# A change to a kernel

A Trainium2 kernel in Tile. Each change is traced through the code before it is run; then its result is given, and at the end why.

## The kernel

This version passes the check below. Parts that the changes do not touch are left out, as marked.

~~~python
from contextlib import ExitStack
import concourse.bass as bass
import concourse.tile as tile
from concourse import mybir
from concourse.masks import make_identity
from concourse._compat import with_exitstack
F32 = mybir.dt.float32
U32 = mybir.dt.uint32
AF = mybir.ActivationFunctionType
ALU = mybir.AluOpType
AX = mybir.AxisListType
PSUM = bass.MemoryType.PSUM
DRAM = bass.MemoryType.DRAM
P = 128
EPS = 1e-5
BLK = 16
def _layernorm(nc, small, src, dst, mhalf):
    st = small.tile([P, 6], F32, tag="st", name="st")
    nc.vector.bn_stats(st, src)
    mv = small.tile([P, 2], F32, tag="mv", name="mv")
    nc.vector.bn_aggr(mv, st)
    ve = small.tile([P, 1], F32, tag="ve", name="ve")
    nc.vector.tensor_scalar(ve, mv[:, 1:2], EPS, None, ALU.add)
    rstd = small.tile([P, 1], F32, tag="rstd", name="rstd")
    nc.gpsimd.tensor_tensor(rstd, ve, mhalf, ALU.pow)
    nc.vector.tensor_scalar(dst, src, mv[:, 0:1], rstd, ALU.subtract, ALU.mult)
def _clamp_gate(nc, pool, out, src, mul):
    sgn = pool.tile([P, src.shape[-1]], F32, tag="sgn", name="sgn")
    nc.vector.tensor_scalar(sgn, src, 0.0, 2.0 * mul, ALU.is_ge, ALU.mult)
    mag = pool.tile([P, src.shape[-1]], F32, tag="mag", name="mag")
    nc.scalar.activation(mag, src, AF.Abs)
    nc.vector.tensor_scalar(mag, mag, 0.25, None, ALU.max)
    nc.vector.scalar_tensor_tensor(out, sgn, mul, mag, ALU.subtract, ALU.mult)
def _fp4_steps(nc, work, small, src, dst, n, slope0, first):
    nb = n // BLK
    blocks = lambda t: t.rearrange("p (b k) -> p b k", k=BLK)
    spread = lambda t: t.unsqueeze(2).to_broadcast([P, nb, BLK])
    magic = float(2**21 + 1)
    t = {}
    def scales():
        am = small.tile([P, nb], F32, tag="am", name="am")
        nc.vector.tensor_reduce(am, blocks(src), AX.X, ALU.max, apply_absolute_value=True)
        sc = t["sc"] = small.tile([P, nb], F32, tag="sc", name="sc")
        nc.vector.tensor_scalar(sc, am, 1.0 / 6.0, 1e-12, ALU.mult, ALU.max)
        rs = small.tile([P, nb], F32, tag="rs", name="rs")
        nc.vector.reciprocal(rs, sc)
        xn = t["xn"] = work.tile([P, n], F32, tag="xn", name="xn")
        first.tensor_tensor(blocks(xn), blocks(src), spread(rs), ALU.mult)
    def leads():
        a = t["a"] = work.tile([P, n], F32, tag="a", name="a")
        nc.scalar.activation(a, t["xn"], AF.Abs)
        e = t["e"] = work.tile([P, n], F32, tag="e", name="e")
        nc.scalar.activation(e, a, AF.Identity, bias=slope0, scale=2.2)
    def rounds():
        a, e, xn = t.pop("a"), t.pop("e"), t["xn"]
        nc.vector.scalar_tensor_tensor(e, a, 2.0, e, ALU.add, ALU.max)
        nc.vector.tensor_scalar(e.bitcast(U32), e.bitcast(U32), 0xFFE00000, None, ALU.bitwise_and)
        nc.vector.scalar_tensor_tensor(xn, e, magic, xn, ALU.mult, ALU.add)
        nc.vector.scalar_tensor_tensor(xn, e, -magic, xn, ALU.mult, ALU.add)
    def values():
        xn = t.pop("xn")
        to = xn if dst is None else dst
        nc.gpsimd.tensor_tensor(blocks(to), blocks(xn), spread(t.pop("sc")), ALU.mult)
        return to
    return scales, leads, rounds, values
def _fp4(*args):
    for step in _fp4_steps(*args):
        step()
# ... lines 69 to 87 left out
):
    nc = tc.nc
    L, DM = x.shape
    DI = w_outT.shape[0]
    FF = w_gate.shape[0]
    NS = a_log.shape[2]
    RK = w_dtT.shape[0]
    NK = DM // P
    ND = DI // P
    NF = FF // P
    T = 512
    NJ = T // P
    NC = L // T
    NH = 4
    DH = ND // NH
    GN = 2
    NG = NS // GN
    glob = ctx.enter_context(tc.tile_pool(name="glob", bufs=1))
    dram = ctx.enter_context(tc.tile_pool(name="dram", bufs=1, space=DRAM))
    small = ctx.enter_context(tc.tile_pool(name="small", bufs=4))
    ident = glob.tile([P, P], F32, tag="ident", name="ident")
    make_identity(nc, ident)
    mhalf = glob.tile([P, 1], F32, tag="mhalf", name="mhalf")
    nc.gpsimd.memset(mhalf, -0.5)
    slope0 = glob.tile([P, 1], F32, tag="slope0", name="slope0")
    nc.gpsimd.memset(slope0, -1.72)
    sc = glob.tile([P, NK], F32, tag="silu_c", name="silu_c")
    x1 = [dram.tile([T, DM], F32, tag=f"x1_{k}", name=f"x1_{k}") for k in range(NC)]
    wqs = {
        key: dram.tile([P, a, b], F32, tag=f"wq_{key}", name=f"wq_{key}")
        for key, a, b in (("g", NK, FF), ("u", NK, FF), ("d", NF, DM))
    }
    rows = dram.tile([2, DM], F32, tag="rows", name="rows")
    with ExitStack() as ma:
        wp = ma.enter_context(tc.tile_pool(name="wa", bufs=1))
        xp = ma.enter_context(tc.tile_pool(name="xp", bufs=3))
        xcp = ma.enter_context(tc.tile_pool(name="xcp", bufs=2 * ND + 4))
        zp = ma.enter_context(tc.tile_pool(name="zp", bufs=2))
        w_o = wp.tile([P, ND, DM], F32, tag="w_o", name="w_o")
        cw = wp.tile([P, ND, 4], F32, tag="cw", name="cw")
        bdt = wp.tile([P, ND], F32, tag="bdt", name="bdt")
        dsk = wp.tile([P, ND], F32, tag="dsk", name="dsk")
        na = wp.tile([P, ND, NS], F32, tag="na", name="na")
        state = wp.tile([P, ND, NS], F32, tag="state", name="state")
        tail = wp.tile([P, ND, 3], F32, tag="tail", name="tail")
        sa = wp.tile([P, NK], F32, tag="sa", name="sa")
        ca1 = wp.tile([P, NK], F32, tag="ca1", name="ca1")
        wi = ma.enter_context(tc.tile_pool(name="wi", bufs=1))
        w_in = wi.tile([P, NK, 2 * DI], F32, tag="w_in", name="w_in")
        w_xp = wi.tile([P, ND, RK + 2 * NS], F32, tag="w_xp", name="w_xp")
        w_dt = wi.tile([RK, DI], F32, tag="w_dt", name="w_dt")
        s1 = ma.enter_context(tc.tile_pool(name="s1", bufs=1))
        s2 = ma.enter_context(tc.tile_pool(name="s2", bufs=2))
        scr = ma.enter_context(tc.tile_pool(name="scr", bufs=2, space=DRAM))
        SLOT_S = NG * DH
        SLOT_C = NH * SLOT_S
        NSLOT = NC * SLOT_C
        hT, xcs, bcd, dbcs, deltas, dus, zs, ys, bct, xts, pend = ({} for _ in range(11))
        events = {}
        BEGIN, GAP, END = range(3)
        def at(slot, moment, fn, *args):
            events.setdefault((slot, moment), []).append((fn, args))
        def run(slot, moment):
            for fn, args in events.pop((slot, moment), ()):
                fn(*args)
        pools = {}
        def mm_tile(name):
            return pools["mm"].tile([P, T], F32, tag="mm", name=name)
        def cv_tile(name):
            return pools["cv"].tile([P, T], F32, tag="cv", name=name)
        def load_x(k, j, key):
            xt = xp.tile([P, DM], F32, tag="x", name=f"x{key}_{k}_{j}")
            nc.sync.dma_start(xt, x[k * T + j * P : k * T + (j + 1) * P, :])
            xts[key, k, j] = xt
        def norm(k, j):
            xt = xts["n", k, j]
            st = small.tile([P, 6], F32, tag="st", name="st")
            nc.vector.bn_stats(st, xt)
            mv = small.tile([P, 2], F32, tag="mv", name="mv")
            nc.vector.bn_aggr(mv, st)
            ve = small.tile([P, 1], F32, tag="ve", name="ve")
            nc.vector.tensor_scalar(ve, mv[:, 1:2], EPS, None, ALU.add)
            rstd = small.tile([P, 1], F32, tag="rstd", name="rstd")
            nc.gpsimd.tensor_tensor(rstd, ve, mhalf, ALU.pow)
            pend["mv", k, j] = mv, rstd
        def norm_x(k, j):
            xt = xts.pop(("n", k, j))
            mv, rstd = pend.pop(("mv", k, j))
            off = small.tile([P, 1], F32, tag="off", name="off")
            nc.vector.tensor_scalar(off, mv[:, 0:1], rstd, -1.0, ALU.mult, ALU.mult)
            xh = s1.tile([P, DM], F32, tag="xh", name=f"xh_{k}_{j}")
            nc.scalar.activation(xh, xt, AF.Identity, bias=off, scale=rstd)
            pend["xh", k, j] = xh
        def norm_t(k, j):
            if j == 0:
                hT[k] = s2.tile([P, NK, T], F32, tag="hT", name=f"hT_{k}")
            xh = pend.pop(("xh", k, j))
            pt = cv_tile(f"pt_{k}_{j}")
            for f in range(NK):
                nc.tensor.transpose(pt[:, f * P : (f + 1) * P], xh[:, f * P : (f + 1) * P], ident)
            pend["pt", k, j] = pt
        def norm_out(k, j):
            pt = pend.pop(("pt", k, j))
            for f in range(NK):
                nc.scalar.activation(
                    hT[k][:, f, j * P : (j + 1) * P], pt[:, f * P : (f + 1) * P],
                    AF.Identity, bias=sa[:, f : f + 1], scale=ca1[:, f : f + 1],
                )
        def in_proj(k, o, ps):
            for f in range(NK):
                nc.tensor.matmul(
                    ps, lhsT=w_in[:, f, o : o + P], rhs=hT[k][:, f, :],
                    start=(f == 0), stop=(f == NK - 1),
                )
        def conv_mm(k, d):
            v = cv_tile(f"cv_{k}_{d}")
            in_proj(k, d * P, v)
            pend["v", k, d] = v
        def conv_diag(k, d):
            taps = s1.tile([P, 4, P], F32, tag="taps", name=f"taps_{k}_{d}")
            for i in range(4):
                nc.scalar.activation(taps[:, i, :], ident, AF.Copy, scale=cw[:, d, i : i + 1])
            pend["taps", k, d] = taps
        def conv_raw(k, d):
            v = pend["v", k, d]
            raw = s2.tile([P, T + 3], F32, tag="raw", name=f"raw_{k}_{d}")
            nc.gpsimd.tensor_copy(raw[:, 0:3], tail[:, d, :])
            nc.scalar.activation(raw[:, 3 : T + 3], v, AF.Copy)
            nc.gpsimd.tensor_copy(tail[:, d, :], raw[:, T : T + 3])
            pend["raw", k, d] = raw
        def conv_taps(k, d):
            v, raw, taps = pend["v", k, d], pend["raw", k, d], pend.pop(("taps", k, d))
            for i in range(4):
                nc.tensor.matmul(
                    v, lhsT=taps[:, i, :], rhs=raw[:, i : i + T], start=(i == 0), stop=(i == 3)
                )
        def conv_act(k, d):
            nc.scalar.activation(pend["raw", k, d][:, 0:T], pend["v", k, d], AF.Tanh)
        def conv_out(k, d):
            v, raw = pend.pop(("v", k, d)), pend.pop(("raw", k, d))
            xc = xcp.tile([P, T], F32, tag="xc", name=f"xc_{k}_{d}")
            nc.vector.scalar_tensor_tensor(xc, raw[:, 0:T], 1.0, v, ALU.add, ALU.mult)
            xcs[k, d] = xc
        def x_proj(k, half):
            if half == 0:
                pend["pb", k] = mm_tile(f"pb_{k}")
            pb = pend["pb", k]
            for d in range(half * (ND // 2), (half + 1) * (ND // 2)):
                nc.tensor.matmul(
                    pb[: RK + 2 * NS, :], lhsT=w_xp[:, d, :], rhs=xcs[k, d],
                    start=(d == 0), stop=(d == ND - 1),
                )
        def x_proj_out(k):
            pb = pend.pop(("pb", k))
            dbc = s1.tile([RK + 2 * NS, T], F32, tag="dbc", name=f"dbc_{k}")
            nc.scalar.activation(dbc, pb[: RK + 2 * NS, :], AF.Copy)
            bc = scr.tile([2 * NS, T], F32, tag="bc", name=f"bc_{k}")
            nc.sync.dma_start(bc, dbc[RK:, :])
            dbcs[k], bcd[k] = dbc, bc
        def prep_mm(k, h):
            for i in range(DH):
                d = h * DH + i
                pd = mm_tile(f"pd_{k}_{d}") if i % 2 else cv_tile(f"pd_{k}_{d}")
                nc.tensor.matmul(
                    pd, lhsT=w_dt[:, d * P : (d + 1) * P], rhs=dbcs[k][:RK, :], start=True, stop=True
                )
                pend["pd", k, d] = pd
        def prep(k, h):
            delta = s2.tile([P, DH, T], F32, tag="delta", name=f"delta_{k}_{h}")
            for i in range(DH):
                d = h * DH + i
                nc.scalar.activation(
                    delta[:, i, :], pend.pop(("pd", k, d)), AF.Softplus, bias=bdt[:, d : d + 1]
                )
            deltas[k, h] = delta
        def make_du(k, h, i):
            du = pools["du"].tile([P, T], F32, tag="du", name=f"du_{k}_{h}_{i}")
            nc.gpsimd.tensor_tensor(du, deltas[k, h][:, i, :], xcs[k, h * DH + i], ALU.mult)
            dus[k, h, i] = du
        def z_mm(k, h, j):
            pz = mm_tile(f"pz_{k}_{h}_{j}").rearrange("p (b n) -> p b n", b=2)
            o = DI + h * DH * P
            for b in range(2):
                t0 = (j + b) * P
                for f in range(NK):
                    nc.tensor.matmul(
                        pz[:, b, :], lhsT=hT[k][:, f, t0 : t0 + P], rhs=w_in[:, f, o : o + DH * P],
                        start=(b == 0 and f == 0), stop=(f == NK - 1), skip_group_check=True,
                    )
            pend["z", k, h, j] = pz
        def z_act(k, h, j):
            if j == 0:
                zs[k, h] = zp.tile([P, NJ, DH * P], F32, tag="z", name=f"z_{k}_{h}")
            nc.scalar.activation(zs[k, h][:, j : j + 2, :], pend["z", k, h, j], AF.Tanh, scale=0.5)
        def z_out(k, h, j):
            z = zs[k, h][:, j : j + 2, :]
            nc.vector.scalar_tensor_tensor(z, z, 1.0, pend.pop(("z", k, h, j)), ALU.add, ALU.mult)
        def skip_act(k, d):
            dx = s1.tile([P, T], F32, tag="dx", name=f"dx_{k}_{d}")
            nc.scalar.activation(dx, xcs[k, d], AF.Copy, scale=dsk[:, d : d + 1])
            pend["dx", k, d] = dx
        def add_y(k, h, i, src, start, stop):
            y = ys[k, h]
            for j in range(NJ):
                nc.tensor.matmul(
                    y[:, j, i * P : (i + 1) * P], lhsT=src[:, j * P : (j + 1) * P], rhs=ident,
                    start=start and j % 2 == 0, stop=stop, is_transpose=True, skip_group_check=True,
                )
        def skip(k, d):
            h, i = divmod(d, DH)
            add_y(k, h, i, pend.pop(("dx", k, d)), False, False)
        def gate(k, h, j):
            z = zs[k, h][:, j : j + 2, :]
            nc.vector.tensor_tensor(z, z, ys[k, h][:, j : j + 2, :], ALU.mult)
        def gate_t(k, h, i):
            pg = mm_tile(f"pgt_{k}_{h}_{i}")
            for j in range(NJ):
                nc.tensor.transpose(
                    pg[:, j * P : (j + 1) * P], zs[k, h][:, j, i * P : (i + 1) * P], ident
                )
            pend["pg", k, h, i] = pg
        def gate_out(k, h, i):
            nc.scalar.activation(xcs[k, h * DH + i], pend.pop(("pg", k, h, i)), AF.Copy)
        def out_mm(k, j, half):
            if half == 0:
                pend["po", k, j] = mm_tile(f"po_{k}_{j}")
            for d in range(half * (ND // 2), (half + 1) * (ND // 2)):
                nc.tensor.matmul(
                    pend["po", k, j], lhsT=xcs[k, d][:, j * P : (j + 1) * P], rhs=w_o[:, d, :],
                    start=(d == 0), stop=(d == ND - 1),
                )
        def out_add(k, j):
            xt = xts.pop(("r", k, j))
            nc.vector.tensor_tensor(xt, xt, pend.pop(("po", k, j)), ALU.add)
            nc.sync.dma_start(x1[k][j * P : (j + 1) * P, :], xt)
        def where(slot):
            k, r = divmod(slot, SLOT_C)
            h, r = divmod(r, SLOT_S)
            g, i = divmod(r, DH)
            return k, h, g, i
        def load_bc(n):
            k, h, g, _ = where(n * DH)
            for b, pool in enumerate((pools["b"], pools["c"])):
                t = pool.tile([P, GN, T], F32, tag="bc", name=f"bc{b}_{n}")
                src = bcd[k][b * NS + g * GN : b * NS + (g + 1) * GN, :]
                nc.sync.dma_start(t, src.partition_broadcast(P))
                bct[n, b] = t
        def make_db(slot):
            k, h, g, i = where(slot)
            db = pools["db"].tile([P, GN, T], F32, tag="db", name=f"db_{slot}")
            nc.gpsimd.tensor_tensor(
                db, bct[slot // DH, 0], dus[k, h, i].unsqueeze(1).to_broadcast([P, GN, T]), ALU.mult
            )
            pend["db", slot] = db
        def make_da(slot, q):
            k, h, g, i = where(slot)
            d, n = h * DH + i, g * GN + q
            da = pools["da"].tile([P, T], F32, tag="da", name=f"da_{slot}_{q}")
            nc.scalar.activation(da, deltas[k, h][:, i, :], AF.Exp, scale=na[:, d, n : n + 1])
            pend["da", slot, q] = da
        def add_up(slot, hc):
            k, h, g, i = where(slot)
            if g == 0 and i == 0:
                ys[k, h] = pools["y"].tile([P, NJ, DH * P], F32, tag="y", name=f"y_{k}_{h}")
            for q in range(GN):
                add_y(k, h, i, hc[:, q, :], g == 0 and i == 0 and q == 0, g == NG - 1 and q == GN - 1)
        def unit(slot):
# ... lines 355 to 358 left out
            to = pools["h"].tile([P, GN, T], F32, tag="hp", name=f"hp_{slot}") if far else hs
# ... lines 360 to 370 left out
            for q in range(1, GN):
                if slot + 1 < NSLOT:
                    make_da(slot + 1, q)
            run(slot, GAP)
            if slot + 2 < NSLOT:
                make_db(slot + 2)
            c_rows = bct[slot // DH, 1]
            if far:
                nc.gpsimd.tensor_tensor(to, to, c_rows, ALU.mult)
                at(slot + 2, BEGIN, add_up, slot, to)
            else:
                nc.vector.tensor_copy(carry, hs[:, :, T - 1])
                hc = pools["h"].tile([P, GN, T], F32, tag="hc", name=f"hc_{slot}")
                nc.vector.tensor_tensor(hc, hs, c_rows, ALU.mult)
                if g == 0 and i == 0:
                    at(slot + 1, BEGIN, add_up, slot, hc)
                else:
                    add_up(slot, hc)
            if i == DH - 1:
                del bct[slot // DH, 0], bct[slot // DH, 1]
            run(slot, END)
        for k in range(NC):
            b, e, n = (k - 1) * SLOT_C, k * SLOT_C, (k + 1) * SLOT_C
            for m, o in enumerate((-3, -1, 15, 21, 37, 43, 45, 47)):
                h, j = divmod(m, 2)
                at(e + o, BEGIN, z_mm, k, h, 2 * j)
                at(e + o + 1, GAP, z_act, k, h, 2 * j)
                at(e + o + 1, END, z_out, k, h, 2 * j)
            for j, o in enumerate((-10, -8, -4, -2)) if k else ():
                at(b + o - 7, BEGIN, load_x, k, j, "n")
                at(b + o - 3, GAP, norm, k, j)
                at(b + o - 2, GAP, norm_x, k, j)
                at(b + o, BEGIN, norm_t, k, j)
                at(b + o + 1, GAP, norm_out, k, j)
            for d in range(ND) if k else ():
                o = b + 6 * d + d // 2 * 2
                at(o, BEGIN, conv_mm, k, d)
                at(o + 1, GAP, conv_raw, k, d)
                at(o + 1, GAP, conv_diag, k, d)
                at(o + 3, BEGIN, conv_taps, k, d)
                at(o + 4, GAP, conv_act, k, d)
                at(o + 5, GAP, conv_out, k, d)
            if k:
                at(b + 54, BEGIN, x_proj, k, 0)
                at(b + 55, BEGIN, x_proj, k, 1)
                at(b + 56, GAP, x_proj_out, k)
            for h, o in enumerate((-6, 12, 26, 40)):
                at(e + o, BEGIN, prep_mm, k, h)
                at(e + o + 1, GAP, prep, k, h)
                r = e + h * SLOT_S
                for i in range(DH):
                    at(e + o + 2 + i, GAP, make_du, k, h, i)
                    at(r + 2 + 4 * i, GAP, skip_act, k, h * DH + i)
                    at(r + 4 + 4 * i, BEGIN, skip, k, h * DH + i)
                r += SLOT_S
                for j in range(0, NJ, 2):
                    at(r, END if j else GAP, gate, k, h, j)
                for i in range(DH):
                    at(r + 1 + 2 * i, BEGIN, gate_t, k, h, i)
                    at(r + 2 + 2 * i, GAP, gate_out, k, h, i)
            for j, o in enumerate((5, 8, 23, 29)):
                at(n + (o - 3 if k < NC - 1 or j == NJ - 1 else j - 4), BEGIN, load_x, k, j, "r")
                at(n + o, BEGIN, out_mm, k, j, 0)
                at(n + o + 1, BEGIN, out_mm, k, j, 1)
                at(n + o + 2, END, out_add, k, j)
        order = ma.enter_context(ExitStack())
        order.enter_context(tc.manual_schedule())
        with tc.tile_pool(name="modp", bufs=1, side="right") as mp, tc.tile_pool(
            name="rawp", bufs=4, side="right"
        ) as rp, tc.tile_pool(name="qp", bufs=2, side="right") as qp, tc.tile_pool(
            name="xnp", bufs=3, side="right"
        ) as xnp, tc.tile_pool(name="qsm", bufs=3, side="right") as qsm, tc.tile_pool(
            name="p1", bufs=1, space=PSUM
        ) as p1, tc.tile_pool(name="p2", bufs=2, space=PSUM) as p2, tc.tile_pool(
            name="p3", bufs=3, space=PSUM
        ) as p3:
            pools.update(mm=p2, cv=p3)
            halves = {}
            def on(h, fn, *args):
                halves.setdefault(h, []).append((fn, args))
            class Work:
                @staticmethod
                def tile(shape, dtype, tag, name):
                    full = (xnp if tag == "xn" else qp).tile([P, 2 * DM], dtype, tag=tag, name=name)
                    return full[:, : shape[1]]
            cc = mp.tile([P, NK], F32, tag="cc", name="cc")
            nc.sync.dma_start(cc, c)
            items = []
            for key, src in (("g", w_gate), ("u", w_up)):
                for r in range(0, NF, 2):
                    items.append((key, src, r, min(2, NF - r)))
            for r in range(NK):
                for o in range(0, NF, 8):
                    items.append(("d", r, o, min(8, NF - o)))
            state_of = {}
            def fetch(m):
                if m >= len(items):
                    return
                key, *what = items[m]
                raw = rp.tile([P, 2 * DM], F32, tag="raw", name=f"wraw_{m}")
                if key == "d":
                    r, o, nb = what
                    raw = raw[:, : nb * P]
                    nc.sync.dma_start(raw, w_down[r * P : (r + 1) * P, o * P : (o + nb) * P])
                else:
                    src, r, nr = what
                    raw = raw[:, : nr * DM]
                    nc.sync.dma_start(
                        raw.rearrange("p (b n) -> p b n", b=nr),
                        src[r * P : (r + nr) * P, :].rearrange("(b p) n -> p b n", p=P),
                    )
                state_of[m] = _fp4_steps(
                    nc, Work, qsm, raw, None, raw.shape[1], slope0, nc.gpsimd
                )
            def step(m, n):
                state_of[m, n] = state_of[m][n]()
            def turn(m):
                q = state_of.pop((m, 3))
                state_of[m, "pt"] = pts = []
                for b0 in range(0, q.shape[1] // P, 4):
                    nb = min(4, q.shape[1] // P - b0)
                    pt = p2.tile([P, 4, P], F32, tag="pt", name=f"pt_{m}_{b0}")
                    for b in range(nb):
                        nc.tensor.transpose(pt[:, b, :], q[:, (b0 + b) * P : (b0 + b + 1) * P], ident)
                    pts.append((b0, nb, pt))
            def keep(m):
                key, *what = items[m]
                for b0, nb, pt in state_of.pop((m, "pt")):
                    wt = qp.tile([P, NK, P], F32, tag="wt", name=f"wt_{m}_{b0}")
                    if key == "d":
                        r, o, _ = what
                        nc.vector.tensor_tensor(
                            wt[:, :nb, :], pt[:, :nb, :],
                            gates["b"][:, r * P : (r + 1) * P].unsqueeze(1).to_broadcast([P, nb, P]),
                            ALU.mult,
                        )
                        nc.sync.dma_start(
                            wqs["d"][:, o + b0 : o + b0 + nb, r * P : (r + 1) * P], wt[:, :nb, :]
                        )
                    else:
                        r = what[1] + b0 // NK
                        nc.scalar.activation(wt, pt, AF.Copy)
                        nc.sync.dma_start(wqs[key][:, :, r * P : (r + 1) * P], wt)
            gates = {}
            def mod_fetch(idx):
                state_of["mod", idx] = wms = []
                for b in range(2):
                    wm = rp.tile([P, 2, DM], F32, tag="raw", name=f"wm_{idx}_{b}")
                    nc.sync.dma_start(
                        wm,
                        wmod[b * 2 * P : (b + 1) * 2 * P, idx * DM : (idx + 1) * DM].rearrange(
                            "(k p) n -> p k n", p=P
                        ),
                    )
                    wms.append(wm)
            def mod_mm(idx):
                wms = state_of.pop(("mod", idx))
                gates[idx] = ps = mm_tile(f"mod_{idx}")
                for k in range(NK):
                    nc.tensor.matmul(
                        ps, lhsT=scb[:, k, :], rhs=wms[k // 2][:, k % 2, :],
                        start=(k == 0), stop=(k == NK - 1),
                    )
            def mod_row(idx):
                row = mp.tile([1, DM], F32, tag="row", name=f"row{idx}")
                nc.vector.tensor_scalar(row, gates.pop(idx)[0:1, :], float(idx - 3), None, ALU.add)
                nc.sync.dma_start(rows[idx - 3 : idx - 2, :], row)
            def mod_gate(idx, key, mul):
                gates[key] = mp.tile([P, DM], F32, tag="gate", name=f"gate_{key}")
                _clamp_gate(nc, mp, gates[key], gates.pop(idx), mul)
            def gate_wo(d):
                nc.gpsimd.tensor_tensor(w_o[:, d, :], w_o[:, d, :], gates["a"], ALU.mult)
            wm = [w_o[:, idx * NK : (idx + 1) * NK, :] for idx in range(2)]
            def shift_scale(idx):
                pc = p1.tile([P, NK], F32, tag="pc", name=f"pc_{idx}")
                for f in range(NK):
                    for k in range(NK):
                        nc.tensor.matmul(
                            pc[:, f : f + 1], lhsT=wm[idx][:, k, f * P : (f + 1) * P],
                            rhs=sc[:, k : k + 1], start=(k == 0), stop=(k == NK - 1),
                        )
                if idx == 0:
                    nc.vector.tensor_copy(sa, pc)
                else:
                    nc.vector.tensor_scalar(ca1, pc, 1.0, None, ALU.add)
            def load_wm(idx):
                nc.sync.dma_start(
                    wm[idx], wmod[:, idx * DM : (idx + 1) * DM].rearrange("(k p) n -> p k n", p=P)
                )
            def load_wo():
                nc.sync.dma_start(w_o, w_outT.rearrange("(k p) n -> p k n", p=P))
            def load_rest():
                nc.sync.dma_start(w_xp, w_xpT.rearrange("(k p) n -> p k n", p=P))
                nc.sync.dma_start(w_dt, w_dtT)
                nc.sync.dma_start(bdt, b_dt)
                nc.sync.dma_start(dsk, d_skip)
            def load_z():
                nc.sync.dma_start(
                    w_in[:, :, DI:], w_inT[:, DI:].rearrange("(k p) n -> p k n", p=P)
                )
            def neg_a():
                nc.vector.tensor_scalar(cw, cw, 0.5, None, ALU.mult)
                nc.scalar.activation(na, na, AF.Exp)
                nc.vector.tensor_scalar(na, na, -1.0, None, ALU.mult)
            load_x(0, 0, "n")
            load_wm(0)
            load_wm(1)
            load_x(0, 1, "n")
            load_x(0, 2, "n")
            fetch(0)
            nc.sync.dma_start(w_in[:, :, :DI], w_inT[:, :DI].rearrange("(k p) n -> p k n", p=P))
            nc.sync.dma_start(cw, w_conv)
            fetch(1)
            nc.sync.dma_start(na, a_log)
            fetch(2)
            th = mp.tile([P, NK], F32, tag="th", name="th")
            nc.scalar.activation(th, cc, AF.Tanh, scale=0.5)
            nc.vector.tensor_scalar(cc, cc, 0.5, None, ALU.mult)
            nc.vector.scalar_tensor_tensor(sc, th, 1.0, cc, ALU.add, ALU.mult)
            nc.gpsimd.memset(state, 0.0)
            nc.gpsimd.memset(tail, 0.0)
# ... lines 592 to 594 left out
            scb = mp.tile([P, NK, P], F32, tag="scb", name="scb")
            nc.vector.tensor_copy(scb, sc.unsqueeze(2).to_broadcast([P, NK, P]))
            NI = len(items)
            for m in range(NI):
                on(2 * m, fetch, m + 3)
# ... lines 600 to 605 left out
            for j in range(1, NJ):
                on(j - 1, norm, 0, j)
                on(j - 1, norm_x, 0, j)
                on(j - 1, norm_t, 0, j) if j < NJ - 1 else on(6, norm_t, 0, j)
            on(0, load_x, 0, NJ - 1, "n")
            on(0, shift_scale, 0)
            on(1, shift_scale, 1)
            for j in range(NJ):
                on(5 if j < NJ - 1 else 6, norm_out, 0, j)
            on(4, neg_a)
            on(8, load_rest)
            on(7, load_wo)
            on(14, load_z)
            for d in range(ND):
                h = 7 + 3 * d
# ... lines 621 to 626 left out
            on(7 + 3 * ND - 3, x_proj, 0, 0)
            on(7 + 3 * ND + 2, x_proj, 0, 1)
            on(7 + 3 * ND + 2, x_proj_out, 0)
            for h, idx in ((12, 2), (18, 5), (24, 3), (28, 4)):
                on(h - 3, mod_fetch, idx)
                on(h, mod_mm, idx)
                if idx in (3, 4):
                    on(h + 1, mod_row, idx)
            on(13, mod_gate, 2, "a", 0.5)
            for d in range(ND):
                on(15 + d, gate_wo, d)
            on(24, mod_gate, 5, "b", 1.0)
            for h in range(max(halves) + 1):
                for fn, args in halves.pop(h, ()):
                    fn(*args)
        own = dict(reuse_waits="tile")
        with ExitStack() as sa_:
            for name, bufs in (("du", 2 * DH), ("b", 3), ("c", 3), ("db", 3), ("h", 2)):
                pools[name] = sa_.enter_context(
                    tc.tile_pool(name=f"{name}p", bufs=bufs, side="right", **own)
                )
            for name, bufs in (("mm", 1), ("y", 1), ("cv", 1)):
                pools[name] = ma.enter_context(
                    tc.tile_pool(name=f"p{name}", bufs=bufs, space=PSUM, **own)
                )
            pools["da"] = sa_.enter_context(tc.tile_pool(name="pda", bufs=GN, space=PSUM, **own))
            ph = sa_.enter_context(tc.tile_pool(name="ph", bufs=1, space=PSUM, **own))
            hs = ph.tile([P, GN, T], F32, tag="hs", name="hs")
            first, last = min(events)[0], max(events)[0]
            for slot in range(first, NSLOT):
                run(slot, BEGIN)
                if slot == -2:
                    load_bc(0)
# ... lines 660 to 665 left out
                if slot >= 0:
                    if slot % DH == 0 and slot // DH + 2 < NSLOT // DH:
                        load_bc(slot // DH + 2)
                    unit(slot)
                else:
                    run(slot, GAP)
                    run(slot, END)
        order.close()
        wq = ctx.enter_context(tc.tile_pool(name="wq", bufs=1, side="right", **own))
        wg = wq.tile([P, NK, FF], F32, tag="wg", name="wg")
        wu = wq.tile([P, NK, FF], F32, tag="wu", name="wu")
        sb = wq.tile([P, DM], F32, tag="sb", name="sb")
        cb1 = wq.tile([P, DM], F32, tag="cb1", name="cb1")
        NCH = [(o, min(512, FF - o)) for o in range(0, FF, 512)]
        nc.sync.dma_start(sb, rows[0:1, :].partition_broadcast(P))
        nc.sync.dma_start(cb1, rows[1:2, :].partition_broadcast(P))
        for o, w in NCH:
            for t, key in ((wg, "g"), (wu, "u")):
                nc.sync.dma_start(t[:, :, o : o + w], wqs[key][:, :, o : o + w])
        for slot in range(NSLOT, last + 1):
            for moment in (BEGIN, GAP, END):
                run(slot, moment)
    with ExitStack() as fa:
        wq2 = fa.enter_context(tc.tile_pool(name="wq2", bufs=1, **own))
        wd = wq2.tile([P, NF, DM], F32, tag="wd", name="wd")
        nc.sync.dma_start(wd, wqs["d"])
        wide = fa.enter_context(tc.tile_pool(name="wide", bufs=2, **own))
        work = fa.enter_context(tc.tile_pool(name="fwork", bufs=2, **own))
        fsm = fa.enter_context(tc.tile_pool(name="fsm", bufs=3, **own))
        io = fa.enter_context(tc.tile_pool(name="fio", bufs=3, **own))
        pdn = fa.enter_context(tc.tile_pool(name="pdn", bufs=2, space=PSUM, **own))
        pgu = fa.enter_context(tc.tile_pool(name="pgu", bufs=2, space=PSUM, **own))
        ptp = fa.enter_context(tc.tile_pool(name="ptp", bufs=2, space=PSUM, **own))
        def transposed(src, nblk, put):
            for b0 in range(0, nblk, 4):
                nb = min(4, nblk - b0)
                pt = ptp.tile([P, 4, P], F32, tag="mm", name="pt")
                for b in range(nb):
                    nc.tensor.transpose(pt[:, b, :], src[:, (b0 + b) * P : (b0 + b + 1) * P], ident)
                put(b0, nb, pt)
        NT = L // P
        def head(t):
            xt = io.tile([P, DM], F32, tag="x1", name=f"x1_{t}")
            nc.sync.dma_start(xt, x1[t // NJ][t % NJ * P : (t % NJ + 1) * P, :])
            h2 = work.tile([P, DM], F32, tag="h2", name=f"h2_{t}")
            _layernorm(nc, small, xt, h2, mhalf)
            nc.gpsimd.tensor_tensor(h2, h2, cb1, ALU.mult)
            nc.gpsimd.tensor_tensor(h2, h2, sb, ALU.add)
            q = work.tile([P, DM], F32, tag="xq", name=f"xq_{t}")
            _fp4(nc, work, fsm, h2, q, DM, slope0, nc.vector)
            return xt, q
        def up(t, q):
            qT = work.tile([P, NK, P], F32, tag="xqT", name=f"xqT_{t}")
            transposed(q, NK, lambda b0, nb, pt: nc.scalar.activation(
                qT[:, b0 : b0 + nb, :], pt[:, :nb, :], AF.Copy))
            hb = wide.tile([P, FF], F32, tag="h", name=f"h_{t}")
            for o, w in NCH:
                pg = pgu.tile([P, 512], F32, tag="pg", name=f"pg_{t}_{o}")
                pu = pgu.tile([P, 512], F32, tag="pu", name=f"pu_{t}_{o}")
                for ps, wt in ((pg, wg), (pu, wu)):
                    for k in range(NK):
                        nc.tensor.matmul(
                            ps[:, :w], lhsT=qT[:, k, :], rhs=wt[:, k, o : o + w],
                            start=(k == 0), stop=(k == NK - 1),
                        )
                g = wide.tile([P, 512], F32, tag="g", name=f"g_{t}_{o}")
                nc.scalar.activation(g[:, :w], pg[:, :w], AF.Silu)
                nc.vector.tensor_tensor(hb[:, o : o + w], g[:, :w], pu[:, :w], ALU.mult)
            hq = wide.tile([P, FF], F32, tag="q", name=f"hq_{t}")
            _fp4(nc, work, fsm, hb, hq, FF, slope0, nc.vector)
            return hq
        def down(t, xt, hq):
            hT = wide.tile([P, NF, P], F32, tag="hqT", name=f"hqT_{t}")
            transposed(hq, NF, lambda b0, nb, pt: nc.scalar.activation(
                hT[:, b0 : b0 + nb, :], pt[:, :nb, :], AF.Copy))
            po = pdn.tile([P, DM], F32, tag="po", name=f"po2_{t}")
            for f in range(NF):
                nc.tensor.matmul(
                    po, lhsT=hT[:, f, :], rhs=wd[:, f, :], start=(f == 0), stop=(f == NF - 1)
                )
            nc.vector.tensor_tensor(xt, xt, po, ALU.add)
            nc.sync.dma_start(out[t * P : (t + 1) * P, :], xt)
        nxt, pend = head(0), None
        for t in range(NT):
            xt, q = nxt
# ... lines 751 to 753 left out
            if pend is not None:
# ... lines 755 to 757 left out
def kernel(**inputs):
# ... lines 759 to 762 left out
    from concourse.bass_utils import run_bass_kernel_spmd as _run
    a = {k[3:]: _np.asarray(v) for k, v in inputs.items()}
    x = a["attn_x"]
    cols = lambda v: v.reshape((-1, 128) + v.shape[1:]).swapaxes(0, 1)
    laid = {
        "x": x[0],
# ... lines 769 to 777 left out
        "w_up": a["ffn_w_up"],
        "w_down": a["ffn_w_down"],
        "c": cols(a["c"][0]),
        "wmod": a["wmod"],
# ... lines 782 to 784 left out
    for name, v in laid.items():
        v = _np.ascontiguousarray(v)
        arrays[f"in_{name}_dram"] = v
        args.append(nc.dram_tensor(f"in_{name}_dram", v.shape, _mybir.dt.from_np(v.dtype), kind="ExternalInput").ap())
    args.append(nc.dram_tensor("out_0_dram", laid["x"].shape, _mybir.dt.from_np(_np.dtype("float32")), kind="ExternalOutput").ap())
# ... lines 790 to 794 left out
~~~

## The check

Each version is built for the chip and then run in the instruction-level simulator with its race detector on. The run must end, and the outputs must be finite and agree with the reference within bounds. A version can fail by a data race, a semaphore race, a deadlock, NaN or inf, wrong values, a read of memory that it has not written, or a refusal by the build. The simulator fills memory that was never written with NaN and refuses most reads of bytes that still belong to an earlier tile. Tile gives a tile its slot at its first write; tiles of one tag take their slots in the order in which the code first writes them, while other ready work may be reordered; a deadlock over slots is found when the kernel is built.

## Change 1, to the kernel above

~~~diff
--- before.py
+++ after.py
@@ -115,9 +115,9 @@
     x1 = [dram.tile([T, DM], F32, tag=f"x1_{k}", name=f"x1_{k}") for k in range(NC)]
     wqs = {
         key: dram.tile([P, a, b], F32, tag=f"wq_{key}", name=f"wq_{key}")
-        for key, a, b in (("g", NK, FF), ("u", NK, FF), ("d", NF, DM))
+        for key, a, b in (("g", NK, FF), ("u", NK, FF))
     }
-    rows = dram.tile([2, DM], F32, tag="rows", name="rows")
+    rows = dram.tile([3, DM], F32, tag="rows", name="rows")
     with ExitStack() as ma:
         wp = ma.enter_context(tc.tile_pool(name="wa", bufs=1))
         xp = ma.enter_context(tc.tile_pool(name="xp", bufs=3))
@@ -151,6 +151,9 @@
             for fn, args in events.pop((slot, moment), ()):
                 fn(*args)
         pools = {}
+        def run_all(slot):
+            for moment in (BEGIN, GAP, END):
+                run(slot, moment)
         def mm_tile(name):
             return pools["mm"].tile([P, T], F32, tag="mm", name=name)
         def cv_tile(name):
@@ -396,7 +399,7 @@
                 at(e + o, BEGIN, z_mm, k, h, 2 * j)
                 at(e + o + 1, GAP, z_act, k, h, 2 * j)
                 at(e + o + 1, END, z_out, k, h, 2 * j)
-            for j, o in enumerate((-10, -8, -4, -2)) if k else ():
+            for j, o in enumerate((-14, -12, -10, -8) if k == 1 else (-10, -8, -4, -2)) if k else ():
                 at(b + o - 7, BEGIN, load_x, k, j, "n")
                 at(b + o - 3, GAP, norm, k, j)
                 at(b + o - 2, GAP, norm_x, k, j)
@@ -459,26 +462,16 @@
             for key, src in (("g", w_gate), ("u", w_up)):
                 for r in range(0, NF, 2):
                     items.append((key, src, r, min(2, NF - r)))
-            for r in range(NK):
-                for o in range(0, NF, 8):
-                    items.append(("d", r, o, min(8, NF - o)))
             state_of = {}
             def fetch(m):
                 if m >= len(items):
                     return
-                key, *what = items[m]
-                raw = rp.tile([P, 2 * DM], F32, tag="raw", name=f"wraw_{m}")
-                if key == "d":
-                    r, o, nb = what
-                    raw = raw[:, : nb * P]
-                    nc.sync.dma_start(raw, w_down[r * P : (r + 1) * P, o * P : (o + nb) * P])
-                else:
-                    src, r, nr = what
-                    raw = raw[:, : nr * DM]
-                    nc.sync.dma_start(
-                        raw.rearrange("p (b n) -> p b n", b=nr),
-                        src[r * P : (r + nr) * P, :].rearrange("(b p) n -> p b n", p=P),
-                    )
+                _, src, r, nr = items[m]
+                raw = rp.tile([P, 2 * DM], F32, tag="raw", name=f"wraw_{m}")[:, : nr * DM]
+                nc.sync.dma_start(
+                    raw.rearrange("p (b n) -> p b n", b=nr),
+                    src[r * P : (r + nr) * P, :].rearrange("(b p) n -> p b n", p=P),
+                )
                 state_of[m] = _fp4_steps(
                     nc, Work, qsm, raw, None, raw.shape[1], slope0, nc.gpsimd
                 )
@@ -487,30 +480,18 @@
             def turn(m):
                 q = state_of.pop((m, 3))
                 state_of[m, "pt"] = pts = []
-                for b0 in range(0, q.shape[1] // P, 4):
-                    nb = min(4, q.shape[1] // P - b0)
-                    pt = p2.tile([P, 4, P], F32, tag="pt", name=f"pt_{m}_{b0}")
-                    for b in range(nb):
-                        nc.tensor.transpose(pt[:, b, :], q[:, (b0 + b) * P : (b0 + b + 1) * P], ident)
-                    pts.append((b0, nb, pt))
+                for b in range(items[m][3]):
+                    pt = p2.tile([P, NK, P], F32, tag="pt", name=f"pt_{m}_{b}")
+                    for f in range(NK):
+                        o = b * DM + f * P
+                        nc.tensor.transpose(pt[:, f, :], q[:, o : o + P], ident)
+                    pts.append(pt)
             def keep(m):
-                key, *what = items[m]
-                for b0, nb, pt in state_of.pop((m, "pt")):
-                    wt = qp.tile([P, NK, P], F32, tag="wt", name=f"wt_{m}_{b0}")
-                    if key == "d":
-                        r, o, _ = what
-                        nc.vector.tensor_tensor(
-                            wt[:, :nb, :], pt[:, :nb, :],
-                            gates["b"][:, r * P : (r + 1) * P].unsqueeze(1).to_broadcast([P, nb, P]),
-                            ALU.mult,
-                        )
-                        nc.sync.dma_start(
-                            wqs["d"][:, o + b0 : o + b0 + nb, r * P : (r + 1) * P], wt[:, :nb, :]
-                        )
-                    else:
-                        r = what[1] + b0 // NK
-                        nc.scalar.activation(wt, pt, AF.Copy)
-                        nc.sync.dma_start(wqs[key][:, :, r * P : (r + 1) * P], wt)
+                key, _, r, _ = items[m]
+                for b, pt in enumerate(state_of.pop((m, "pt"))):
+                    wt = qp.tile([P, NK, P], F32, tag="wt", name=f"wt_{m}_{b}")
+                    nc.scalar.activation(wt, pt, AF.Copy)
+                    nc.sync.dma_start(wqs[key][:, :, (r + b) * P : (r + b + 1) * P], wt)
             gates = {}
             def mod_fetch(idx):
                 state_of["mod", idx] = wms = []
@@ -535,24 +516,26 @@
                 row = mp.tile([1, DM], F32, tag="row", name=f"row{idx}")
                 nc.vector.tensor_scalar(row, gates.pop(idx)[0:1, :], float(idx - 3), None, ALU.add)
                 nc.sync.dma_start(rows[idx - 3 : idx - 2, :], row)
+            def gate_row():
+                nc.sync.dma_start(rows[2:3, :], gates["b"][0:1, :])
             def mod_gate(idx, key, mul):
                 gates[key] = mp.tile([P, DM], F32, tag="gate", name=f"gate_{key}")
                 _clamp_gate(nc, mp, gates[key], gates.pop(idx), mul)
             def gate_wo(d):
                 nc.gpsimd.tensor_tensor(w_o[:, d, :], w_o[:, d, :], gates["a"], ALU.mult)
             wm = [w_o[:, idx * NK : (idx + 1) * NK, :] for idx in range(2)]
+            pc2 = p1.tile([P, 2, NK], F32, tag="pc", name="pc")
             def shift_scale(idx):
-                pc = p1.tile([P, NK], F32, tag="pc", name=f"pc_{idx}")
+                pc = pc2[:, idx, :]
                 for f in range(NK):
                     for k in range(NK):
                         nc.tensor.matmul(
                             pc[:, f : f + 1], lhsT=wm[idx][:, k, f * P : (f + 1) * P],
                             rhs=sc[:, k : k + 1], start=(k == 0), stop=(k == NK - 1),
                         )
-                if idx == 0:
-                    nc.vector.tensor_copy(sa, pc)
-                else:
-                    nc.vector.tensor_scalar(ca1, pc, 1.0, None, ALU.add)
+            def shift_scale_out():
+                nc.vector.tensor_copy(sa, pc2[:, 0, :])
+                nc.vector.tensor_scalar(ca1, pc2[:, 1, :], 1.0, None, ALU.add)
             def load_wm(idx):
                 nc.sync.dma_start(
                     wm[idx], wmod[:, idx * DM : (idx + 1) * DM].rearrange("(k p) n -> p k n", p=P)
@@ -610,32 +593,36 @@
             on(0, load_x, 0, NJ - 1, "n")
             on(0, shift_scale, 0)
             on(1, shift_scale, 1)
+            on(4, neg_a)
+            on(4, shift_scale_out)
             for j in range(NJ):
                 on(5 if j < NJ - 1 else 6, norm_out, 0, j)
-            on(4, neg_a)
+            on(7, load_wo)
             on(8, load_rest)
-            on(7, load_wo)
-            on(14, load_z)
+            on(11, load_z)
             for d in range(ND):
-                h = 7 + 3 * d
+                h = 7 + 5 * d // 2
                 on(h, conv_mm, 0, d)
                 on(h + 1, conv_raw, 0, d)
                 on(h + 1, conv_diag, 0, d)
                 on(h + 2, conv_taps, 0, d)
                 on(h + 3, conv_act, 0, d)
                 on(h + 4, conv_out, 0, d)
-            on(7 + 3 * ND - 3, x_proj, 0, 0)
-            on(7 + 3 * ND + 2, x_proj, 0, 1)
-            on(7 + 3 * ND + 2, x_proj_out, 0)
-            for h, idx in ((12, 2), (18, 5), (24, 3), (28, 4)):
-                on(h - 3, mod_fetch, idx)
+            on(20, x_proj, 0, 0)
+            on(29, x_proj, 0, 1)
+            on(29, x_proj_out, 0)
+            for h, idx in ((14, 2), (18, 5), (22, 3), (25, 4)):
+                on(h - 4, mod_fetch, idx)
                 on(h, mod_mm, idx)
                 if idx in (3, 4):
                     on(h + 1, mod_row, idx)
-            on(13, mod_gate, 2, "a", 0.5)
+            on(15, mod_gate, 2, "a", 0.5)
             for d in range(ND):
-                on(15 + d, gate_wo, d)
-            on(24, mod_gate, 5, "b", 1.0)
+                on(16 + d, gate_wo, d)
+            on(25, mod_gate, 5, "b", 1.0)
+            on(26, gate_row)
+            for slot in range(-21, -4):
+                on(max(12, 33 + slot) if slot < -6 else 30, run_all, slot)
             for h in range(max(halves) + 1):
                 for fn, args in halves.pop(h, ()):
                     fn(*args)
@@ -652,10 +639,10 @@
             pools["da"] = sa_.enter_context(tc.tile_pool(name="pda", bufs=GN, space=PSUM, **own))
             ph = sa_.enter_context(tc.tile_pool(name="ph", bufs=1, space=PSUM, **own))
             hs = ph.tile([P, GN, T], F32, tag="hs", name="hs")
-            first, last = min(events)[0], max(events)[0]
-            for slot in range(first, NSLOT):
+            last = max(events)[0]
+            for slot in range(-4, NSLOT):
                 run(slot, BEGIN)
-                if slot == -2:
+                if slot == -4:
                     load_bc(0)
                     load_bc(1)
                 if slot == -1:
@@ -683,12 +670,12 @@
             for t, key in ((wg, "g"), (wu, "u")):
                 nc.sync.dma_start(t[:, :, o : o + w], wqs[key][:, :, o : o + w])
         for slot in range(NSLOT, last + 1):
-            for moment in (BEGIN, GAP, END):
-                run(slot, moment)
+            run_all(slot)
     with ExitStack() as fa:
         wq2 = fa.enter_context(tc.tile_pool(name="wq2", bufs=1, **own))
         wd = wq2.tile([P, NF, DM], F32, tag="wd", name="wd")
-        nc.sync.dma_start(wd, wqs["d"])
+        gb = wq2.tile([P, DM], F32, tag="gb", name="gb")
+        nc.sync.dma_start(gb, rows[2:3, :].partition_broadcast(P))
         wide = fa.enter_context(tc.tile_pool(name="wide", bufs=2, **own))
         work = fa.enter_context(tc.tile_pool(name="fwork", bufs=2, **own))
         fsm = fa.enter_context(tc.tile_pool(name="fsm", bufs=3, **own))
@@ -703,6 +690,15 @@
                 for b in range(nb):
                     nc.tensor.transpose(pt[:, b, :], src[:, (b0 + b) * P : (b0 + b + 1) * P], ident)
                 put(b0, nb, pt)
+        def quantize_down():
+            for r in range(NK):
+                raw = wide.tile([P, FF], F32, tag="h", name="wraw")
+                nc.sync.dma_start(raw, w_down[r * P : (r + 1) * P, :])
+                q = wide.tile([P, FF], F32, tag="q", name="wq_q")
+                _fp4(nc, work, fsm, raw, q, FF, slope0, nc.vector)
+                transposed(q, NF, lambda b0, nb, pt: nc.vector.tensor_tensor(
+                    wd[:, b0 : b0 + nb, r * P : (r + 1) * P], pt[:, :nb, :],
+                    gb[:, r * P : (r + 1) * P].unsqueeze(1).to_broadcast([P, nb, P]), ALU.mult))
         NT = L // P
         def head(t):
             xt = io.tile([P, DM], F32, tag="x1", name=f"x1_{t}")
@@ -751,6 +747,8 @@
             if t + 1 < NT:
                 nxt = head(t + 1)
             hq = up(t, q)
+            if t == 0:
+                quantize_down()
             if pend is not None:
                 down(*pend)
             pend = (t, xt, hq)
~~~

### Trace

1. Hunks in order.
- `wqs` loses "d"; `rows` grows to 3 rows.
- `run_all(slot)` is added.
- For k == 1 the norm offsets become -14, -12, -10, -8.
- `items` loses the "d" entries; `fetch`, `turn` and `keep` handle only "g" and "u" (tags `raw`, `pt`, `wt`).
- `gate_row` stores `gates["b"]` row 0 to `rows[2:3]`.
- `pc2` is one PSUM tile [P, 2, NK]; `shift_scale_out` evacuates it.
- The halves are renumbered: convs, `x_proj` at 20 and 29, mods at 14, 18, 22, 25, `mod_gate` at 15 and 25, slots -21 to -5 at halves 12 to 30.
- The slot loop starts at -4, and `load_bc(0)`, `load_bc(1)` move there.
- `wd` is no longer loaded; `gb` is loaded from `rows[2:3]`; `quantize_down` fills `wd` after `up(0)`.

2. Sizes. `wm` takes `w_o[:, idx * NK : (idx + 1) * NK, :]` for idx 0 and 1, and `x` rows fit one bank, as `mod_mm` implies with DM = 512, NK = 4. That needs ND ≥ 8. With ND = 8, DH = 2. The conv halves are 7 + 5*d//2: 7, 9, 12, 14, 17, 19, 22, 24.

3. `pc2`. Are two groups of sums in one bank safe? Column f runs k = 0..3 to its end before column f+1 starts. A later `start` clears bits of the bank and leaves the data, as the Trainium skill's PSUM page states for `first_mm`. The finished columns of idx 0 survive idx 1. Readers come at half 4, writers at halves 0 and 1, and `norm_out` reads `sa`, `ca1` at 5 and 6. Sound.

4. `x_proj` operands. Half 0 of the projection reads `xcs[0, 0..3]`; `conv_out` of d = 3 is at 14 + 4 = 18, before 20. The second half reads d up to 7, written at 24 + 4 = 28, before 29. The data exist on time.

5. Early slots. For k = 1, b = 0, the loads fall at -21, -19, -17, -15, `norm_t` at -14, -12, -10, -8, and the last `norm_out` at -7. `on(max(12, 33 + slot) ...)` puts -21 at 12 and -7 at 26. Slots -6 and -5 (`prep_mm`, `prep` for k = 0, h = 0) go to 30, after `x_proj_out` at 29 filled `dbcs[0]`. `make_du` for h = 0 is at -4 and -3, inside the new loop where `pools["du"]` exists. No event is earlier than -21. No PSUM tile crosses the change of pools: `pd` tiles are popped at -5, `pt` at -7.

6. `hT`: `s2` has two buffers, hT_0 and hT_1, both live. They fit, and hT_2 comes much later.

7. PSUM tag `mm` in the first phase. `pools.update(mm=p2, cv=p3)` with `p2` of `bufs=2`, so `mm` has two slots; `pt` is another tag. Banks: p1 1, p2 2 + 2, p3 3, total 8, so no further slot exists. Users of `mm` are `mod_mm` and `x_proj`, then `prep_mm` at 30. Lifetimes from first write to last read:
- mod_2: 14 to 15 (`on(15, mod_gate, 2, ...)`).
- mod_5: 18 to 25 (`on(25, mod_gate, 5, "b", 1.0)`).
- pb_0: 20 to 29 (`x_proj` half 0 writes it, `x_proj_out` reads it).
- mod_3: 22 to 23 (`mod_row`).
- mod_4: 25 to 26.
Question: where does mod_3 get its slot at 22? mod_5 and pb_0 hold both.

8. Which release can serve mod_3? Either the `_clamp_gate` reads of mod_5 at 25 (`nc.vector.tensor_scalar(sgn, src, ...)` and the scalar Abs), or `x_proj_out` at 29. The latter needs `x_proj` half 1 at 29, on TensorE behind `mod_mm(3)`. The former is on VectorE in half 25. Before it, in half 23, VectorE has `mod_row(3)`: `nc.vector.tensor_scalar(row, gates.pop(idx)[0:1, :], ...)`, which reads mod_3.

9. The cycle: `mod_mm(3)` on TensorE waits for the `sgn` read of mod_5; that read stands on VectorE behind `mod_row(3)`; `mod_row(3)` waits for `mod_mm(3)`. Could a scheduler lift `mod_gate(5)` above `mod_row(3)`? The phase is under `order.enter_context(tc.manual_schedule())`, and the halves are issued as a hand-written order, so the written order is taken to stand. The Trainium skill states on its PSUM page that the ScalarE and VectorE queues are strict FIFO, so nothing on the chip reorders them either. The lines left out around the step schedule cannot free mod_5 or pb_0, since each name is popped only at the places quoted.

10. Did the old schedule have this? mod_5 lived 18 to 24, mod_3 was written at 24, pb_0 began at 7 + 24 - 3 = 28, and mod_4 at 28. At 24 mod_5 and mod_3 filled two slots. At 28 mod_4 and pb_0 did. The count never reached three. The move of `x_proj` half 0 to 20 creates the third.

11. `cv` tag, three slots. Convs hold h to h + 4: at 16, d = 2 (12 to 16) and d = 3 (14 to 18) are live, and at 17 d = 3 and 4. Norm tiles at 33 - 14 = 19, 21, 23, 25 last one half; at 19 d = 4 (17 to 21), d = 5 (19 to 23) and the norm tile make three. At 21, d = 4, d = 5 and one norm tile make three. At 24 d = 6 (22 to 26), d = 7 and the norm tile from 23 make three. This stays at the limit.

12. `raw` tag, four buffers: mod tiles now wait 4 halves. Lines 600 to 605 are left out, so the wait cannot be closed exactly; the verdict does not lean on it.

13. The tail. `gb` adds 2 KiB per partition, while FF is not printed, so no sum is formed. `rows[2:3]` is written by `gate_row` at 26, after `gates["b"]` at 25. `quantize_down` writes all of `wd` before `down(0)`, with `r` used immediately in the lambda. In tag `q` (2 slots) hq_0 stays live while four `wq_q` tiles pass through the other slot; slots come from a free pool, so each waits only for its predecessor's transposes. hq_1 follows likewise. DVE reads one PSUM operand there and writes SBUF, which is legal.

14. Ranking. The three live `mm` tiles at half 22 come first and do not depend on timing. The remaining places are closed or only tight. The forecast is a slot deadlock found at the build, with `mod_mm(3)` unable to get a bank. The remaining doubt is whether the manual schedule really keeps `mod_row(3)` ahead of `mod_gate(5)`.

Verdict before the run: it deadlocks (chance of passing: 11 in 100).

### Result

The version deadlocked.

~~~text
DeadlockException: Deadlock detected!
Tile mod_3_887 (needed by I-888, InstMatmult from kernel.py::511) is waiting for a slot of tag 'mm' of pool 'p2' (bufs=2); all of that tag's slots are held by mod_5_727, pb_0_810.
If the tiles on a line above must be live at the same time, raise bufs= for their tag or give some of them another tag.
  line 788, in kernel: with _tile.TileContext(nc) as tc:
~~~

## Trying a fix

Steps 7 to 10 found this fault: `mod_3` waits in `p2` (bufs=2) while `mod_5` and `pb_0` hold both `mm` slots. A repair must open `pb_0` after `mod_gate` reads `mod_5` at half 25; advancing that gate instead would meet `gates["a"]`, whose tag has one buffer and is read through half 23.

~~~diff
--- before.py
+++ after.py
@@ -609,5 +609,5 @@
                 on(h + 3, conv_act, 0, d)
                 on(h + 4, conv_out, 0, d)
-            on(20, x_proj, 0, 0)
+            on(26, x_proj, 0, 0)
             on(29, x_proj, 0, 1)
             on(29, x_proj_out, 0)
~~~

At 22 `mod_5` and `mod_3` fill the two slots, at 25 `mod_5` and `mod_4`, and at 26 `mod_4` and `pb_0`; three never meet. Half 1 still follows at 29 and `prep_mm` at 30, and the operands are ready. The `cv` counts stay at three and are untouched. What remains is a fault that the build had hidden: the `raw` waits through lines left out, or the SBUF space for `gb`. Chance of passing: 86 in 100.

The patched version passed the check.

The pass confirms that opening `pb_0` at half 26 cures the fault for the check. It also shows that neither the `raw` waits nor the space for `gb` makes the check fail, though it gives no number for either; the patched version was not run on a chip. The patch gives up the early start of `x_proj` half 0. Placing `mod_3` and `mod_4` one after the other past half 25 is another place to mend, untested, so the word "must" in the text before the patch is too strong.

## Why change 1 failed

By the check's text, tiles of one tag are first written in the order in which the code writes them. If `tc.manual_schedule()` also keeps the other work of each engine in its written order, a slot must come from a last use that does not itself wait for the waiting write, through its data or through work ahead of it on its engine. That it does so is inferred from its name and from the deadlock, since its code is not printed. The original calendar provided that: `mod_5` was read at half 24, where `mod_3` began, and `pb_0` began only at 28, so two slots sufficed.

On a chip. The build stops while the instructions are being ordered, so no program exists and nothing reaches a chip.

The trace in hindsight. The forecast was right. Step 7 decided it by listing the lifetimes of tag `mm`, and step 8 showed that both releases come later in the order. Recounted, the spans in step 7 and the older spans in step 10 hold. Step 9's doubt, whether `mod_gate(5)` might be lifted above `mod_row(3)`, is settled for this build: it did not free the slot. Steps 2 and 13 use DM = 512, which is inferred from the printed tile shapes, and steps 2, 4, 10 and 11 use ND = 8. Step 12 stayed open because of left-out lines; the patched version leaves those `raw` waits as they were and passes, so they do not deadlock in the check. The trace named no second fault, and the runs showed none.

To carry over. When work is moved to other steps under a manual schedule, list for each tag whose slots are reused, in PSUM or SBUF, the first write and last use of every tile. Where the live count exceeds `bufs`, check that no needed release waits for the write that waits for it, through its data or through work ahead of it on its engine.
